# Second-layer attention-logit loop of the two-layer GATv2 kernel: all four edge additions on VectorE, and logits finished one trip late as in the first layer

A Trainium2 kernel in raw Bass, reviewed for correctness before it was run.

## The reference

~~~python
import numpy as np
import jax
import jax.numpy as jnp
def _softmax(x, axis=-1):
    return jax.nn.softmax(x, axis=axis)
def _gelu(x):
    return jax.nn.gelu(x, approximate=True)
def _silu(x):
    return jax.nn.silu(x)
def _sigmoid(x):
    return jax.nn.sigmoid(x)
def _layernorm(x, axis=-1, eps=1e-05):
    m = jnp.mean(x, axis=axis, keepdims=True)
    v = jnp.var(x, axis=axis, keepdims=True)
    return (x - m) / jnp.sqrt(v + eps)
def _scatter_add(tgt, idx, src, axis=0):
    return tgt.at[idx].add(src)
def _segment_sum(src, seg, n):
    return jax.ops.segment_sum(src, seg, n)
kernel_name = 'mk_gnn_preln_d1_gnn_r32_3dbe6e'
def setup_inputs(seed: int=0):
    np.random.seed(seed)
    _w = jnp.asarray
    def _rec_inputs():
        import jax
        import jax.numpy as jnp
        _gk = jax.random.key(seed)
        x = -0.000364 + 1 * jax.random.normal(jax.random.fold_in(_gk, 1), (625, 768), jnp.float32)
        src = jax.random.randint(jax.random.fold_in(_gk, 2), (20000,), 0, 625, jnp.int32)
        dst = jnp.minimum((625 * jax.random.uniform(jax.random.fold_in(_gk, 3), (20000,)) ** 2.0).astype(jnp.int32), 19999)
        _o = jnp.argsort(dst, stable=True)
        src = src[_o]
        dst = dst[_o]
        return (x, src, dst)
    x, src, dst = _rec_inputs()
    def _L0_gnn_setup():
        import jax, jax.numpy as jnp
        import numpy as np
        N, E, DIM, HEADS = (625, 10000, 768, 8)
        HD = DIM // HEADS
        EPS = 1e-05
        def layer_norm(x, w, b):
            mu = jnp.mean(x, axis=-1, keepdims=True)
            var = jnp.var(x, axis=-1, keepdims=True)
            return (x - mu) * jax.lax.rsqrt(var + EPS) * w + b
        def gatv2(x, src, dst, Ws, bs, Wd, bd, attn):
            H, D = attn.shape
            fs = (x @ Ws + bs).reshape(-1, H, D)
            fd = (x @ Wd + bd).reshape(-1, H, D)
            e = jax.nn.leaky_relu(fs[src] + fd[dst], 0.2)
            logits = jnp.einsum('ehd,hd->eh', e, attn)
            m = jax.ops.segment_max(logits, dst, num_segments=N)
            ex = jnp.exp(logits - m[dst])
            denom = jax.ops.segment_sum(ex, dst, num_segments=N)
            alpha = ex / denom[dst]
            out = jax.ops.segment_sum(alpha[:, :, None] * fs[src], dst, num_segments=N)
            return jax.nn.elu(out)
        key = jax.random.key(seed)
        ks = jax.random.split(key, 10)
        s = 1.0 / np.sqrt(DIM)
        return {'x': jax.random.normal(ks[0], (N, DIM), jnp.float32), 'src': jax.random.randint(ks[1], (E,), 0, N, jnp.int32), 'dst': jax.random.randint(ks[2], (E,), 0, N, jnp.int32), 'W1s': jax.random.normal(ks[3], (DIM, DIM), jnp.float32) * s, 'b1s': jnp.zeros((DIM,), jnp.float32), 'W1d': jax.random.normal(ks[4], (DIM, DIM), jnp.float32) * s, 'b1d': jnp.zeros((DIM,), jnp.float32), 'attn1': jax.random.normal(ks[5], (HEADS, HD), jnp.float32) * s, 'ln1_w': jnp.ones((DIM,), jnp.float32), 'ln1_b': jnp.zeros((DIM,), jnp.float32), 'Wos': jax.random.normal(ks[6], (DIM, DIM), jnp.float32) * s, 'bos': jnp.zeros((DIM,), jnp.float32), 'Wod': jax.random.normal(ks[7], (DIM, DIM), jnp.float32) * s, 'bod': jnp.zeros((DIM,), jnp.float32), 'attno': jax.random.normal(ks[8], (1, DIM), jnp.float32) * s, 'lno_w': jnp.ones((DIM,), jnp.float32), 'lno_b': jnp.zeros((DIM,), jnp.float32)}
    _L0_gnn_all = _L0_gnn_setup()
    _L0_gnn_in = {k: v for k, v in _L0_gnn_all.items() if k in ('W1s', 'b1s', 'W1d', 'b1d', 'attn1', 'ln1_w', 'ln1_b', 'Wos', 'bos', 'Wod', 'bod', 'attno', 'lno_w', 'lno_b')}
    del _L0_gnn_all
    return {'x': x, 'src': src, 'dst': dst, 'L0_gnn_W1s': _L0_gnn_in['W1s'], 'L0_gnn_b1s': _L0_gnn_in['b1s'], 'L0_gnn_W1d': _L0_gnn_in['W1d'], 'L0_gnn_b1d': _L0_gnn_in['b1d'], 'L0_gnn_attn1': _L0_gnn_in['attn1'], 'L0_gnn_ln1_w': _L0_gnn_in['ln1_w'], 'L0_gnn_ln1_b': _L0_gnn_in['ln1_b'], 'L0_gnn_Wos': _L0_gnn_in['Wos'], 'L0_gnn_bos': _L0_gnn_in['bos'], 'L0_gnn_Wod': _L0_gnn_in['Wod'], 'L0_gnn_bod': _L0_gnn_in['bod'], 'L0_gnn_attno': _L0_gnn_in['attno'], 'L0_gnn_lno_w': _L0_gnn_in['lno_w'], 'L0_gnn_lno_b': _L0_gnn_in['lno_b']}
def reference(x, src, dst, L0_gnn_W1s, L0_gnn_b1s, L0_gnn_W1d, L0_gnn_b1d, L0_gnn_attn1, L0_gnn_ln1_w, L0_gnn_ln1_b, L0_gnn_Wos, L0_gnn_bos, L0_gnn_Wod, L0_gnn_bod, L0_gnn_attno, L0_gnn_lno_w, L0_gnn_lno_b):
    import jax
    import jax.numpy as jnp
    def _L0_gnn_ref(x, src, dst, W1s, b1s, W1d, b1d, attn1, ln1_w, ln1_b, Wos, bos, Wod, bod, attno, lno_w, lno_b):
        import jax, jax.numpy as jnp
        import numpy as np
        N, E, DIM, HEADS = (625, 10000, 768, 8)
        HD = DIM // HEADS
        EPS = 1e-05
        def layer_norm(x, w, b):
            mu = jnp.mean(x, axis=-1, keepdims=True)
            var = jnp.var(x, axis=-1, keepdims=True)
            return (x - mu) * jax.lax.rsqrt(var + EPS) * w + b
        def gatv2(x, src, dst, Ws, bs, Wd, bd, attn):
            H, D = attn.shape
            fs = (x @ Ws + bs).reshape(-1, H, D)
            fd = (x @ Wd + bd).reshape(-1, H, D)
            e = jax.nn.leaky_relu(fs[src] + fd[dst], 0.2)
            logits = jnp.einsum('ehd,hd->eh', e, attn)
            m = jax.ops.segment_max(logits, dst, num_segments=N)
            ex = jnp.exp(logits - m[dst])
            denom = jax.ops.segment_sum(ex, dst, num_segments=N)
            alpha = ex / denom[dst]
            out = jax.ops.segment_sum(alpha[:, :, None] * fs[src], dst, num_segments=N)
            return jax.nn.elu(out)
        h = gatv2(x, src, dst, W1s, b1s, W1d, b1d, attn1).reshape(N, DIM)
        h = layer_norm(h + x, ln1_w, ln1_b)
        out = gatv2(h, src, dst, Wos, bos, Wod, bod, attno).reshape(N, DIM)
        return layer_norm(out, lno_w, lno_b)
    h = jnp.maximum(_layernorm(x, axis=-1), 0.0)
    x = x + _L0_gnn_ref(h, src, dst, L0_gnn_W1s, L0_gnn_b1s, L0_gnn_W1d, L0_gnn_b1d, L0_gnn_attn1, L0_gnn_ln1_w, L0_gnn_ln1_b, L0_gnn_Wos, L0_gnn_bos, L0_gnn_Wod, L0_gnn_bod, L0_gnn_attno, L0_gnn_lno_w, L0_gnn_lno_b)
    return x
_drawn_inputs = setup_inputs
def setup_inputs(seed=0):
    import zlib
    import numpy as np
    out = dict(_drawn_inputs(seed))
    spreads = {'L0_gnn_b1s': (0.0, 0.1),
     'L0_gnn_b1d': (0.0, 0.8),
     'L0_gnn_ln1_w': (1.0, 0.2),
     'L0_gnn_ln1_b': (0.0, 0.1),
     'L0_gnn_bos': (0.0, 0.1),
     'L0_gnn_bod': (0.0, 0.8),
     'L0_gnn_lno_w': (1.0, 0.2),
     'L0_gnn_lno_b': (0.0, 0.1)}
    factors = {'L0_gnn_W1d': 8.0, 'L0_gnn_attn1': 3.432}
    for name, (base, spread) in spreads.items():
        noise = np.random.default_rng([zlib.crc32(name.encode()), seed]).standard_normal(out[name].shape)
        drawn = base * np.exp(spread * noise) if base else spread * noise
        out[name] = jnp.asarray(drawn.astype(out[name].dtype))
    for name, factor in factors.items():
        out[name] = (out[name] * factor).astype(out[name].dtype)
    return out
~~~

## The kernel before

This version passed the check below.

Parts that the change does not touch are left out, as marked.

~~~python
import concourse.bass as bass
from concourse import mybir
from contextlib import ExitStack
def gnn_kernel(nc, x, src, dst, W1s, b1s, W1d, b1d, attn1, ln1_w, ln1_b,
               Wos, bos, Wod, bod, attno, lno_w, lno_b, out):
    f32, bf16, i32 = mybir.dt.float32, mybir.dt.bfloat16, mybir.dt.int32
    ALU, ACT, AX = mybir.AluOpType, mybir.ActivationFunctionType, mybir.AxisListType
    ds = bass.ds
    P = 128
    N, D = x.shape
    E = src.shape[0]
    NC = -(-N // P)
    NLAST = N - (NC - 1) * P
    KC = D // P
    H1 = attn1.shape[0]
    G = 4
    QT = -(-((E + (G - 1) * N) // G) // P)
    ROW = D + 8
    HALF = ROW // 2
    EP = 125
    ET = E // EP
    assert EP * ET == E and N <= NC * P and QT * P * G >= E
    LO = 32
    HI = NC * P // LO
    NEG = -1.0e30
    EPS = 1e-5
    RING = 3
    LOOPS = QT // RING
    ITEMS = QT + NC - 1
    src_sorted = nc.dram_tensor("src_sorted", [E + ET, 1], i32).ap()
    src_win = nc.dram_tensor("src_win", [E + 1, G], i32).ap()
    fs_table = [nc.dram_tensor(f"fs_table{l}", [NC * P, ROW], f32).ap() for l in range(2)]
    fd_table = [nc.dram_tensor(f"fd_table{l}", [NC * P, ROW], f32).ap() for l in range(2)]
    h_saved = nc.dram_tensor("h_saved", [P, NC * D], f32).ap()
    ctx = ExitStack()
    with ctx:
        def sb(name, shape, dt=f32):
            return ctx.enter_context(nc.sbuf_tensor(name, shape, dt))
        def sem(name):
            return ctx.enter_context(nc.semaphore(name))
# ... lines 41 to 64 left out
        ps = ctx.enter_context(nc.psum_tensor("ps", [P, 8, 512], f32))
# ... lines 66 to 123 left out
        joint = cx([NC, P])
        base = cx([NC, P])
        rank = cx([NC, P])
        pos_f = ch([1])
# ... lines 128 to 138 left out
        run = cz([2, NC])
        first = cz([2, NC])
        posn = cz([2, NC])
        posi = cz([2 * NC], i32)
# ... lines 143 to 156 left out
        def combine_views(H):
# ... lines 158 to 175 left out
            v["zrow"] = cg([512], bf16)
            return v
        wts = gflat[:, 0:2 * KC * D].rearrange("p (m k n) -> p m k n", m=2, k=KC)
        edges_in = sem("edges_in")
# ... lines 180 to 211 left out
        norm_ready = sem("norm_ready")
        h_stored = sem("h_stored")
        hT_mm = sem("hT_mm")
        hT_ready = sem("hT_ready")
        proj_mm = sem("proj_mm")
        proj_read = sem("proj_read")
        tbl_ready = sem("tbl_ready")
        tbl_stored = [sem(f"tbl_stored{k}") for k in range(4)]
        prep_done = sem("prep_done")
        idx_ready = [sem(f"idx_ready{l}") for l in range(2)]
        rows_in_a = [[sem(f"rows_in_a{l}_{r}") for r in range(RING)] for l in range(2)]
        rows_in_b = [[sem(f"rows_in_b{l}_{r}") for r in range(RING)] for l in range(2)]
        lin_step = [sem(f"lin_step{l}") for l in range(2)]
        lin_ready = [sem(f"lin_ready{l}") for l in range(2)]
        dlt_ready = [sem(f"dlt_ready{l}") for l in range(2)]
        exp_done = [sem(f"exp_done{l}") for l in range(2)]
        prod_ready = [sem(f"prod_ready{l}") for l in range(2)]
        sum_mm = [sem(f"sum_mm{l}") for l in range(2)]
        sum_saved = [sem(f"sum_saved{l}") for l in range(2)]
        seg_in = sem("seg_in")
        seg_mm = sem("seg_mm")
        z_added = [sem(f"z_added{l}") for l in range(2)]
        z_used = [sem(f"z_used{l}") for l in range(2)]
        loop_step = [sem(f"loop_step{l}") for l in range(2)]
        gmax_saved = [sem(f"gmax_saved{l}") for l in range(2)]
        w_arg = sem("w_arg")
        w_mm = sem("w_mm")
        w_ready = sem("w_ready")
        wT_ready = sem("wT_ready")
        comb_const = sem("comb_const")
        hot_ready = [sem(f"hot_ready{l}") for l in range(2)]
        item_mm = [sem(f"item_mm{l}") for l in range(2)]
        mean_ready = sem("mean_ready")
        elu_exp = sem("elu_exp")
        kept_in = sem("kept_in")
        y_ready = sem("y_ready")
        y_stored = sem("y_stored")
        heads = (H1, 1)
        params = ((W1s, b1s, W1d, b1d, attn1, ln1_w, ln1_b), (Wos, bos, Wod, bod, attno, lno_w, lno_b))
        class Link:
            def __init__(self, eng, s):
                self.eng, self.s, self.n = eng, s, 0
            def __call__(self, ins):
                self.need(self.note(ins))
            def note(self, ins):
                self.n += 1
                ins.then_inc(self.s, 1)
                return self.n
            def need(self, count):
                self.eng.wait_ge(self.s, count)
        def bc(ap, axis, n):
            v = ap.unsqueeze(axis)
            shape = list(v.shape)
            shape[axis] = n
            return v.to_broadcast(shape)
        def stored_target(l, k):
            per_layer = len([n for n in range(2 * NC) if n % 4 == k])
            return 16 * per_layer * (l + 1)
        def kept(c):
            return fflat[:, c * D:(c + 1) * D] if c < RING else zflat[:, (c - RING) * D:(c - RING + 1) * D]
        def gmx(l):
            return gmax[:, :, :] if l == 0 else gmax[:, :, :].rearrange("p t h -> p (t h)")[:, 0:QT].unsqueeze(2)
        block = ctx.enter_context(nc.Block())
        @block.sync
        def _(sp):
# ... lines 277 to 318 left out
            for l in range(2):
# ... lines 320 to 325 left out
                if l == 0:
# ... lines 327 to 329 left out
                    sp.dma_start(zflat[:, 0:(NC - RING) * D], h_saved[:, RING * D:NC * D]).then_inc(kept_in, 16)
                else:
                    sp.dma_start(fflat[:, 0:RING * D].rearrange("p (c d) -> p c d", c=RING),
                                 x[0:RING * P, :].rearrange("(c p) d -> p c d", p=P)).then_inc(kept_in, 16)
                    for c in range(RING, NC):
                        k = P if c < NC - 1 else NLAST
                        sp.dma_start(kept(c)[0:k, :], x[c * P:c * P + k, :]).then_inc(kept_in, 16)
                sp.wait_ge(item_mm[l], ITEMS)
# ... lines 338 to 342 left out
            for c in range(NC):
                k = P if c < NC - 1 else NLAST
                sp.wait_ge(y_ready, c + 1)
                sp.dma_start(out[c * P:c * P + k, :], xt[0:k, c, :]).then_inc(y_stored, 16)
            sp.wait_ge(y_stored, 16 * NC)
        @block.gpsimd
        def _(po):
            step = Link(po, pool_step)
            def take_wait(k=0):
                return nc.gpsimd.tensor_tensor(turn[:, k + 1:k + 2], turn[:, 0:1], turn[:, 0:1], ALU.add)
            step(nc.gpsimd.memset(turn[:, :], 0))
            step(nc.gpsimd.memset(dst_n[96:P, :], 1 << 20))
            nc.gpsimd.memset(srcwin[:, :], 0).then_inc(consts_ready, 1)
            step(nc.gpsimd.memset(ident[:, :], 0.0))
            step(nc.gpsimd.affine_select(out=ident[:, :], in_=ident[:, :], compare_op=ALU.not_equal, fill=1.0,
                                         base=0, pattern=[[-1, P]], channel_multiplier=1))
            step(nc.gpsimd.memset(spread[0:LO, :, :], 0.0))
            for r in range(P // LO):
                nc.gpsimd.affine_select(out=spread[0:LO, r, :], in_=spread[0:LO, r, :], compare_op=ALU.not_equal,
                                        fill=1.0, base=r * LO, pattern=[[-1, P]], channel_multiplier=1)
            step(nc.gpsimd.memset(ones, 1.0))
            for tri, op in ((tri_strict, ALU.is_gt), (tri_incl, ALU.is_ge)):
# ... lines 365 to 389 left out
            for t in range(QT):
                po.indirect_dma_start(srcq[:, t, :], None, src_win,
                                      bass.IndirectOffsetOnAxis(ap=e0i[:, t:t + 1], axis=0)).then_inc(srcq_in, 16)
            po.wait_ge(srcq_in, 16 * QT)
            def gathers(l, t, u, trip, first):
                if first:
                    for k in range(4):
# ... lines 397 to 408 left out
                for j in range(G):
# ... lines 410 to 412 left out
                    po.indirect_dma_start(gring[:, u, j, :], None, fs_table[l],
                                          bass.IndirectOffsetOnAxis(ap=slotidx[:, u, j:j + 1], axis=0))\
                        .then_inc((rows_in_a, rows_in_b)[j // 2][l][u], 16)
            def linear(l, t, u, trip):
                H = heads[l]
                po.wait_ge(rows_in_a[l][u], (trip + 1) * 48)
                po.wait_ge(rows_in_b[l][u], (trip + 1) * 32)
                nc.gpsimd.tensor_tensor(lin[:, u, :, 0:H], gring[:, u, :, D:D + H],
                                        bc(fring[:, u, D:D + H], 1, G), ALU.add).then_inc(lin_step[l], 1)
# ... lines 422 to 424 left out
                nc.gpsimd.tensor_tensor(lin[:, u, :, 0:H], lin[:, u, :, 0:H],
                                        bc(mk, 2, H), ALU.add).then_inc(lin_ready[l], 1)
            for l in range(2):
                gathers(l, 0, 0, 0, True)
# ... lines 429 to 447 left out
        def _(act):
# ... lines 449 to 458 left out
            def weigh(l, t, u):
                H = heads[l]
# ... lines 461 to 518 left out
        def _(ve):
# ... lines 520 to 544 left out
            def table(l, n):
                H = heads[l]
# ... lines 547 to 560 left out
                nc.vector.reduce_sum(tbl[:, k, D:D + H], tmp.rearrange("p (h d) -> p h d", h=H),
                                     axis=AX.X).then_inc(tbl_ready, 1)
                ve.wait_ge(tbl_ready, 2 * NC * l + n + 1)
            ve.wait_ge(edges_in, 64)
# ... lines 565 to 573 left out
            for c in range(NC):
                step.need(var_of(c))
                step(nc.vector.bn_aggr(mv[:, c, :], stats[:, c, :]))
            ts(rstd.unsqueeze(2), mv[:, :, 1:2], EPS, None, ALU.add).then_inc(var_ready, 1)
            ve.wait_ge(sd_ready, 1)
            step(nc.vector.reciprocal(rstd, rstd))
            nc.vector.scalar_tensor_tensor(shift, mv[:, :, 0], -1.0, rstd, ALU.mult, ALU.mult).then_inc(norm_ready, 1)
            tt(oh_hi[0:EP, :, :], bc(iota_lo[0:EP, 0:HI], 1, ET), bc(digitf[0:EP, 1, :], 2, HI),
               ALU.is_equal).then_inc(digits_ready, 1)
# ... lines 583 to 596 left out
            step(tt(run, run, tot, ALU.subtract))
            step(tt(first.rearrange("p a b -> p (a b)"), run.rearrange("p a b -> p (a b)"),
                    ps[:, 3, 0:2 * NC], ALU.add))
            step(tt(posn[:, 0, :], first[:, 1, :], cnt[:, 1, :], ALU.add))
            step(nc.vector.tensor_copy(posn[:, 1, :], first[:, 1, :]))
            ve.wait_ge(h_ready[0], NC)
            ve.wait_ge(flag_ready, 1)
            not_sorted = ve.value_load(flag[0:1, 0:1])
            with ve.If(not_sorted > 0):
                for c in range(NC):
                    ts(rank[:, c, :], ident[:, :], first[:, 0, c:c + 1], None, ALU.mult).then_inc(base_in, 1)
                ve.wait_ge(base_mm, 1)
                nc.vector.tensor_copy(base.rearrange("p a b -> p (a b)"), psf[:, 0:NC * P])\
                    .then_inc(base_in, 1)
                with ve.Fori(0, ET) as i:
# ... lines 612 to 614 left out
                    tt(jd, oh_lo[0:EP, ds(i, 1), :].to_broadcast([EP, HI, LO]),
                       bc(oh_hi[0:EP, ds(i, 1), :].rearrange("p a c -> p (a c)"), 2, LO), ALU.mult).then_inc(joint_ready, 1)
                    ve.wait_ge(joint_mm, i + 1)
                    flat = lambda v: v[0:EP, :, :].rearrange("p a b -> p (a b)")
                    tt(flat(rank), psf[0:EP, 0:NC * P], flat(base), ALU.add).then_inc(base_in, 1)
                    ve.wait_ge(base_in, NC + 2 + i * 7)
                    tt(flat(rank), flat(rank), flat(joint), ALU.mult).then_inc(base_in, 1)
                    ve.wait_ge(base_in, NC + 3 + i * 7)
                    nc.vector.reduce_sum(pos_f[0:EP, :], flat(rank), axis=AX.X).then_inc(base_in, 1)
                    ve.wait_ge(base_in, NC + 4 + i * 7)
                    nc.vector.tensor_copy(pos_i[0:EP, :], pos_f[0:EP, :]).then_inc(base_in, 1)
                    ve.wait_ge(base_in, NC + 5 + i * 7)
                    nc.vector.tensor_copy(src_c[0:EP, :], src_e[0:EP, ds(i, 1)]).then_inc(base_in, 1)
                    ve.wait_ge(base_in, NC + 6 + i * 7)
                    tt(base.rearrange("p a b -> p (a b)"), base.rearrange("p a b -> p (a b)"),
                       psf[:, 1024:1024 + NC * P], ALU.add).then_inc(base_in, 1)
                    ve.wait_ge(base_in, NC + 7 + i * 7)
# ... lines 632 to 643 left out
            step(nc.vector.tensor_copy(wB[:, :, 0, :], ohB[:, 0:NC, :]))
            step(tt(wB[:, :, 1, :], ohB[:, 0:NC, :], bc(cnt[:, 0, :], 2, QT), ALU.mult))
            step(tt(wB[:, :, 2, :], ohB[:, 0:NC, :], bc(cnt[:, 1, :], 2, QT), ALU.mult))
            tt(wB2, ohB[:, NC:2 * NC, :], bc(cnt[:, 0, :], 2, QT), ALU.mult).then_inc(prep_in, 1)
            ve.wait_ge(win_in, 32)
            for j in range(G):
# ... lines 650 to 662 left out
            step(tt(e0, qidx, q[:, 2, :], ALU.subtract))
            step(ts(e0, e0, float(G), None, ALU.mult))
            step(tt(e0, e0, q[:, 1, :], ALU.add))
            step(tt(left, q[:, 3, :], e0, ALU.subtract))
            ts(e0i, e0, float(E), None, ALU.min).then_inc(e0_ready, 1)
            table(0, 1)
            step(tt(mask[:, :, :], bc(iota4, 1, QT), bc(left, 2, G), ALU.is_ge))
            step(ts(mask[:, :, :], mask[:, :, :], NEG, None, ALU.mult))
            step(ts(posi[:, 0:NC], run[:, 1, :], float(QT * P - 1), None, ALU.min))
            step(ts(posi[:, 0:NC], posi[:, 0:NC], P.bit_length() - 1, None, ALU.logical_shift_right))
            step(nc.vector.tensor_copy(pdig[:, 0, 0:NC], posi[:, 0:NC]))
            step(tt(pdig[:, 0, 0:NC], pdig[:, 0, 0:NC], iota_lo[:, 0:NC], ALU.add))
            step(ts(chunkof[:, :], iota_lo[:, 0:ITEMS], pdig[:, 0, 1:2], None, ALU.is_ge))
            for c in range(2, NC):
                step(nc.vector.scalar_tensor_tensor(chunkof[:, :], iota_lo[:, 0:ITEMS], pdig[:, 0, c:c + 1],
                                                    chunkof[:, :], ALU.is_ge, ALU.add))
            step(nc.vector.tensor_copy(items[0:1, 1, 0:ITEMS], chunkof[0:1, :]))
            step(tt(items[0:1, 0, 0:ITEMS], iota_lo[0:1, 0:ITEMS], chunkof[0:1, :], ALU.subtract))
            pick(rel, dstq[:, :], float(P))
            nc.vector.memset(redu[:, :, :], 0.0).then_inc(prep_done, 1)
            def logits(l, t, u, trip, first=False):
                H = heads[l]
                late = l == 0
                per = 12 if late else 8
                base = t * per - (2 if late and not first else 0)
                k = [0]
                def mark(ins):
                    k[0] += 1
                    ins.then_inc(loop_step[l], 1)
                    return k[0]
                def need(count):
                    ve.wait_ge(loop_step[l], base + count)
                def add(j):
                    return mark(tt(z[:, j % 2, :], gring[:, u, j, 0:D], fring[:, u, 0:D], ALU.add))
                def weigh(j):
                    kw = dict(accum_out=redu[:, j, 0:1]) if l else {}
                    if j < G - 1:
                        return mark(nc.vector.scalar_tensor_tensor(z[:, j % 2, :], z[:, j % 2, :], 0.0, a08[:, :],
                                                                   ALU.max, ALU.mult, **kw))
                    halves = lambda v: v.rearrange("p (h n) -> p h n", h=2)
                    ve.wait_ge(z_added[l], t + 1)
                    nc.vector.scalar_tensor_tensor(halves(z[:, j % 2, :]), ps[:, 6:8, 0:D // 2], 0.0, halves(a08[:, :]),
                                                   ALU.max, ALU.mult, **kw).then_inc(z_used[l], 1)
                def total(j):
                    return mark(nc.vector.tensor_reduce(redu[:, j, :], z[:, j % 2, :].rearrange("p (h d) -> p h d", h=H),
                                                        axis=AX.X, op=ALU.add)) if l == 0 else k[0]
                ago = late and not first
                tl, ul = (t - 1, (u - 1) % RING) if late else (t, u)
                def logit():
                    ve.wait_ge(lin_ready[l], tl + 1)
                    return mark(tt(lgt[:, :, 0:H], redu[:, :, 0:H], lin[:, ul, :, 0:H], ALU.add))
                def largest():
                    return mark(nc.vector.tensor_reduce(mnow[:, 0:H], lgt[:, :, 0:H].rearrange("p g h -> p h g"),
                                                        axis=AX.X, op=ALU.max))
                ve.wait_ge(rows_in_a[l][u], (trip + 1) * 48)
                if ago:
                    need(0)
                a1 = add(1)
                if ago:
                    n_logit = logit()
                a0 = add(0)
                if ago:
                    need(n_logit)
                    n_max = largest()
                need(a1)
                b1 = weigh(1)
                if ago:
                    need(n_max)
                    finish(l, tl, ul)
                need(a0)
                b0 = weigh(0)
                if l == 0:
                    need(b1)
                    c1 = total(1)
                    need(b0)
                    c0 = total(0)
                else:
                    c0, c1 = b0, b1
                ve.wait_ge(rows_in_b[l][u], (trip + 1) * 32)
                if l == 0:
                    need(c0)
                    a2 = add(2)
                    weigh(3)
                else:
                    need(c1)
                    weigh(3)
                    need(c0)
                    a2 = add(2)
                need(a2)
                b2 = weigh(2)
                if l == 0:
                    ve.wait_ge(z_used[l], t + 1)
                    total(3)
                    need(b2)
                    total(2)
                else:
                    need(b2)
                    ve.wait_ge(z_used[l], t + 1)
                    need(logit())
                    need(largest())
                    finish(l, t, u)
                assert k[0] == per - (2 if late and first else 0)
            def finish(l, t, u):
                H = heads[l]
                tt(dlt[:, u, :, 0:H], lgt[:, :, 0:H], bc(mnow[:, 0:H], 1, G), ALU.subtract).then_inc(dlt_ready[l], 1)
                nc.vector.tensor_copy(gmx(l)[:, ds(t, 1), :].rearrange("p a h -> p (a h)"), mnow[:, 0:H])\
                    .then_inc(gmax_saved[l], 1)
            def segments(l):
                H = heads[l]
                cb = combine_views(H)
                T = QT
                ve.wait_ge(seg_mm, 3 * l + 1)
                step(nc.vector.tensor_copy(cb["mT"][0:T, :, :].rearrange("p h n -> p (h n)"), psf[0:T, 0:H * P]))
                step(nc.vector.tensor_copy(cb["dq"][0:T, :], ps[0:T, 2, 0:P]))
                dq = cb["dq"][0:T, :]
                brk = cb["brk"]
                b3 = brk[0:T, 0:H * P].rearrange("p (h n) -> p h n", h=H)
                step(nc.vector.memset(brk[0:T, :], 1.0))
                step(tt(b3[:, :, 1:P], bc(dq[:, 1:P], 1, H), bc(dq[:, 0:P - 1], 1, H), ALU.not_equal))
                step(ts(brk[0:T, :], brk[0:T, :], NEG, None, ALU.mult))
                fl = lambda v: v[0:T, :, :].rearrange("p h n -> p (h n)")
                step(nc.vector.tensor_tensor_scan(fl(cb["fwd"]), brk[0:T, 0:H * P], fl(cb["mT"]), NEG, ALU.add, ALU.max))
                step(nc.vector.tensor_tensor_scan(fl(cb["seg"])[:, ::-1], brk[0:T, 1:H * P + 1][:, ::-1],
                                                  fl(cb["fwd"])[:, ::-1], NEG, ALU.add, ALU.max))
                for k, at in ((0, 0), (1, P - 1)):
                    step(ts(cb["outer"][0:T, k, :], dq, dq[:, at:at + 1], NEG, ALU.not_equal, ALU.mult))
                    step(nc.vector.tensor_copy(cb["edge"][0:T, k, :], cb["seg"][0:T, :, at]))
                    last = nc.vector.tensor_copy(cb["edge"][0:T, 2 + k, :], dq[:, at:at + 1].to_broadcast([T, H]))
# ... lines 791 to 800 left out
                step(tt(link[0:H, 1:2 * T], fe(cb["dqe"])[:, 1:2 * T], fe(cb["dqe"])[:, 0:2 * T - 1], ALU.not_equal))
                step(ts(link[0:H, :], link[0:H, :], NEG, None, ALU.mult))
                step(nc.vector.tensor_tensor_scan(fe(cb["sf"]), link[0:H, 0:2 * T], fe(cb["val"]), NEG, ALU.add, ALU.max))
                nc.vector.tensor_tensor_scan(fe(cb["sm"])[:, ::-1], link[0:H, 1:2 * T + 1][:, ::-1],
                                             fe(cb["sf"])[:, ::-1], NEG, ALU.add, ALU.max).then_inc(seg_in, 1)
                ve.wait_ge(seg_mm, 3 * l + 3)
                step(nc.vector.tensor_copy(cb["back"][0:T, :, :].rearrange("p k h -> p (k h)"), ps[0:T, 4, 0:2 * H]))
                for k in range(2):
                    step(tt(cb["fwd"][0:T, :, :], bc(cb["outer"][0:T, k, :], 1, H), bc(cb["back"][0:T, k, :], 2, P), ALU.add))
                    step(tt(cb["seg"][0:T, :, :], cb["seg"][0:T, :, :], cb["fwd"][0:T, :, :], ALU.max))
                tt(cb["mT"][0:T, :, :], cb["mT"][0:T, :, :], cb["seg"][0:T, :, :], ALU.subtract).then_inc(w_arg, 1)
                ve.wait_ge(w_mm, l + 1)
# ... lines 813 to 817 left out
            def hot(l, i, u, first, scale_tile):
                H = heads[l]
                cb = combine_views(H)
                if scale_tile and l == 0:
                    row = vres[:, ds(i, 1), :].rearrange("p a n -> p (a n)")
                    wt = cb["w"][:, ds(i, 1), :].rearrange("p a h -> p (a h)")
                    fe = row[:, 0:D].rearrange("p (h d) -> p h d", h=H)
                    ve.wait_ge(w_ready, l + 1)
                    tt(fe, fe, bc(wt, 2, D // H), ALU.mult)
                    tt(row[:, D:ROW], row[:, D:ROW], wt, ALU.mult)
                if not first:
                    ve.wait_ge(item_mm[l], i - (RING - 1))
                ve.wait_ge(comb_const, 2 * l + 2)
                if l == 0:
                    last = ts(cb["hot"][:, u, :], cb["iota"], rel[:, ds(i, 1)], None, ALU.is_equal)
                else:
                    last = ts(cb["hot"][:, u, :], cb["iota"], rel[:, ds(i, 1)], wsel[:, ds(i, 1)],
                              ALU.is_equal, ALU.mult)
                last.then_inc(hot_ready[l], 1)
            def nodes(l):
                H = heads[l]
                ve.wait_ge(item_mm[l], ITEMS)
                dcol = psf[:, NC * D:NC * D + NC * 8].rearrange("p (c h) -> p c h", h=8)[:, :, 0:H]
                dn = den[:, :, 0:H]
                step(ts(dn, dcol, 1e-30, None, ALU.max))
                step(nc.vector.reciprocal(dn, dn))
                for c in range(NC):
                    pc = psf[:, c * D:(c + 1) * D].rearrange("p (h d) -> p h d", h=H)
                    tt(xt[:, c, :].rearrange("p (h d) -> p h d", h=H), pc, bc(dn[:, c, :], 2, D // H), ALU.mult)\
                        .then_inc(mean_ready, 1)
                if l == 0:
                    table_consts(1)
                ve.wait_ge(kept_in, (32, 32 + 16 * (1 + NC - RING))[l])
                for c in range(NC + 1):
                    b = c - 1
                    if c < NC:
                        v = xt[:, c, :]
                        ve.wait_ge(mean_ready, NC * l + c + 1)
                        ve.wait_ge(elu_exp, NC * l + c + 1)
                        now = step.note(nc.vector.scalar_tensor_tensor(v, v, 0.0, expneg[:, c, :], ALU.max, ALU.add))
                    if c:
                        w = xt[:, b, :]
                        ve.wait_ge(sd_ready, NC * l + b + 2)
                        ago = step.note(nc.vector.reciprocal(rstd[:, b:c], rstd[:, b:c]))
                    if c < NC:
                        step.need(now)
                        if l == 0:
                            now = step.note(nc.vector.scalar_tensor_tensor(v, v, -1.0, kept(c), ALU.add, ALU.add))
                        else:
                            now = step.note(ts(v, v, -1.0, None, ALU.add))
                    if c:
                        step.need(ago)
                        ago = step.note(ts(w, w, mv[:, b, 0:1], rstd[:, b:c], ALU.subtract, ALU.mult))
                    if c < NC:
                        step.need(now)
                        now = var_of(c)
                    if c:
                        ve.wait_ge(ln_in, 32 * (l + 1))
                        step.need(ago)
                        ago = step.note(tt(w, w, lnw, ALU.mult))
                    if c < NC:
                        step.need(now)
                        now = step.note(nc.vector.bn_aggr(mv[:, c, :], stats[:, c, :]))
                    if c:
                        step.need(ago)
                        if l == 0:
                            tt(ht[:, b, :], w, lnb, ALU.add).then_inc(h_ready[1], 1)
                        else:
                            ago = step.note(tt(w, w, lnb, ALU.add))
                    if c < NC:
                        step.need(now)
                        ts(rstd[:, c:c + 1], mv[:, c, 1:2], EPS, None, ALU.add).then_inc(var_ready, 1)
                    if c and l:
                        step.need(ago)
                        tt(w, w, kept(b), ALU.add).then_inc(y_ready, 1)
                    if l == 0 and c == NC - 2:
                        table(1, 0)
            for l in range(2):
                for n in range(1 if l else 2, 2 * NC):
                    table(l, n)
                for t in range(RING):
                    logits(l, t, t, 0, t == 0)
                with ve.Fori(1, LOOPS) as i:
                    for u in range(RING):
                        logits(l, i * RING + u, u, i)
                for t in range(LOOPS * RING, QT):
                    logits(l, t, t % RING, t // RING)
                if l == 0:
                    H, t, u, n = heads[l], QT - 1, (QT - 1) % RING, QT * 12 - 2
                    ve.wait_ge(loop_step[l], n)
                    ve.wait_ge(lin_ready[l], QT)
                    tt(lgt[:, :, 0:H], redu[:, :, 0:H], lin[:, u, :, 0:H], ALU.add).then_inc(loop_step[l], 1)
                    ve.wait_ge(loop_step[l], n + 1)
                    nc.vector.tensor_reduce(mnow[:, 0:H], lgt[:, :, 0:H].rearrange("p g h -> p h g"),
                                            axis=AX.X, op=ALU.max).then_inc(loop_step[l], 1)
                    ve.wait_ge(loop_step[l], n + 2)
                    finish(l, t, u)
                segments(l)
                for k in range(RING):
                    hot(l, k, k, True, True)
                with ve.Fori(1, LOOPS) as i:
                    for u in range(RING):
                        hot(l, i * RING + u, u, False, True)
                for k in range(LOOPS * RING, ITEMS):
                    hot(l, k, k % RING, False, k < QT)
                nodes(l)
        @block.tensor
        def _(te):
            mm = nc.tensor.matmul
            def transposes(l, c):
                te.wait_ge(h_ready[l], c + 1)
                if c >= 2:
                    te.wait_ge(hT_ready, NC * l + c - 1)
                for k in range(KC):
                    b = 2 * (c % 2) * 512 + k * P
                    last = nc.tensor.transpose(psf[:, b:b + P], ht[:, c, k * P:(k + 1) * P], ident[:, :])
                last.then_inc(hT_mm, 1)
            def project(l, n):
# ... lines 936 to 977 left out
                        mm(psf[0:m, at:at + 512], lhs, fj[:, 0:512], start=True, stop=True)
                        last = mm(psf[0:m, at + 512:at + NC * P], lhs, fj[:, 512:NC * P], start=True, stop=True)
                    last.then_inc(joint_mm, 1)
            with te.Else():
                te.wait_ge(flag_ready, 1)
            project(0, 1)
            te.wait_ge(prep_in, 3)
            for c in range(NC):
                mm(ps[:, 0, 0:3 * QT], ohA[:, c, :], wB[:, c, :, :].rearrange("p a b -> p (a b)"),
                   start=(c == 0), stop=(c == NC - 1))
            for c in range(NC):
                last = mm(ps[:, 1, 0:QT], ohA[:, NC + c, :], wB2[:, c, :], start=(c == 0), stop=(c == NC - 1))
            last.then_inc(prep_mm, 1)
            te.wait_ge(prep_in, 4)
            fi = imp.rearrange("p a b -> p (a b)")
            mm(ps[:, 2, 0:4 * QT], ones, fi, start=True, stop=True)
            mm(ps[:, 3, 0:4 * QT], tri_incl, fi, start=True, stop=True).then_inc(prep_mm, 1)
            project(0, 2)
            te.wait_ge(e0_ready, 1)
            transposes(0, 2)
            def add_rows(l, t, u, trip, first):
                te.wait_ge(rows_in_a[l][u], (trip + 1) * 48)
                te.wait_ge(rows_in_b[l][u], (trip + 1) * 32)
                if not first:
                    te.wait_ge(z_used[l], t)
                for hf in range(2):
                    at = slice(hf * (D // 2), (hf + 1) * (D // 2))
                    mm(ps[:, 6 + hf, 0:D // 2], ident[:, :], gring[:, u, G - 1, at], start=True, stop=False)
                    last = mm(ps[:, 6 + hf, 0:D // 2], ident[:, :], fring[:, u, at], start=False, stop=True)
                last.then_inc(z_added[l], 1)
            def sums(l, t, u, first):
                if not first:
                    te.wait_ge(sum_saved[l], t - (RING - 1))
                for j in range(G):
                    te.wait_ge(prod_ready[l], t * G + (j + 1))
                    for hf in range(2):
                        last = mm(ps[:, 2 * u + hf, 0:HALF], ident[:, :], gring[:, u, j, hf * HALF:(hf + 1) * HALF],
                                  start=(j == 0), stop=(j == G - 1), skip_group_check=True)
                    last.then_inc(sum_mm[l], 1)
            def item_trip(l, i0, n):
                tiles, chunks = (nc.values_load_multi_w_load_instructions(
                    items[0:1, k, ds(i0, n)], engines=(mybir.EngineType.PE,), min_val=0, max_val=most,
                    skip_runtime_bounds_check_because="the items are made on the chip within these bounds")[1]
                    for k, most in ((0, QT - 1), (1, NC - 1)))
                for u in range(n):
                    item(l, i0 + u, u, tiles[u], chunks[u])
            def item(l, i, u, T, C):
                cb = combine_views(heads[l])
                te.wait_ge(hot_ready[l], i + 1)
                te.wait_ge(comb_const, 2 * l + 2)
                row = vres[:, ds(T, 1), :].rearrange("p a n -> p (a n)")
                third = D // 3
                for k in range(3):
                    mm(psf[:, ds(C * D + k * third, third)], cb["hot"][:, u, :], row[:, k * third:(k + 1) * third],
                       start=False, stop=False, skip_group_check=True)
                dn = row[:, D:ROW] if l == 0 else row[:, D + 1:D + 2]
                mm(psf[:, ds(C * 8 + NC * D, dn.shape[1])], cb["hot"][:, u, :], dn,
                   start=False, stop=False, skip_group_check=True).then_inc(item_mm[l], 1)
            for l in range(2):
                H = heads[l]
                if l:
                    transposes(l, 0)
                for n in range((3, 0)[l], 2 * NC):
                    project(l, n)
                    if n % 2 == 0 and n // 2 + 1 < NC:
                        transposes(l, n // 2 + 1)
                te.wait_ge(proj_read, 2 * NC * (l + 1))
                assert QT % RING
                add_rows(l, 0, 0, 0, True)
                for t in range(RING):
# ... lines 1048 to 1085 left out
_INS = ['x', 'src', 'dst', 'L0_gnn_W1s', 'L0_gnn_b1s', 'L0_gnn_W1d', 'L0_gnn_b1d', 'L0_gnn_attn1', 'L0_gnn_ln1_w',
        'L0_gnn_ln1_b', 'L0_gnn_Wos', 'L0_gnn_bos', 'L0_gnn_Wod', 'L0_gnn_bod', 'L0_gnn_attno', 'L0_gnn_lno_w',
        'L0_gnn_lno_b']
def kernel(**inputs):
# ... lines 1090 to 1095 left out
    for name in _INS:
        a = _np.ascontiguousarray(inputs[name])
        arrays[f"in_{name}_dram"] = a
        args.append(nc.dram_tensor(f"in_{name}_dram", a.shape, _mybir.dt.from_np(a.dtype), kind="ExternalInput").ap())
    out = nc.dram_tensor("out_0_dram", inputs['x'].shape, _mybir.dt.float32, kind="ExternalOutput").ap()
    gnn_kernel(nc, *args, out)
    r = _run(nc, [arrays], core_ids=[0])
    return r.results[0]["out_0_dram"]
~~~

## The change

The second layer used to add the fourth gathered row on TensorE through PSUM banks 6 and 7, and waited out a serial logit, max and subtract chain at the end of every trip. The change moves that fourth addition to VectorE. It also defers each trip's logit, max and subtract into the next trip, so that their latency hides behind the next additions, as the first layer already does. The per-trip mark counts become `PER = (12, 10)`, both layers share one drain after the loop, and `z_added` and `z_used` become single semaphores that only layer 0 uses.

~~~diff
--- before.py
+++ after.py
@@ -229,10 +229,10 @@
         sum_mm = [sem(f"sum_mm{l}") for l in range(2)]
         sum_saved = [sem(f"sum_saved{l}") for l in range(2)]
         seg_in = sem("seg_in")
         seg_mm = sem("seg_mm")
-        z_added = [sem(f"z_added{l}") for l in range(2)]
-        z_used = [sem(f"z_used{l}") for l in range(2)]
+        z_added = sem("z_added")
+        z_used = sem("z_used")
         loop_step = [sem(f"loop_step{l}") for l in range(2)]
         gmax_saved = [sem(f"gmax_saved{l}") for l in range(2)]
         w_arg = sem("w_arg")
         w_mm = sem("w_mm")
@@ -246,8 +246,9 @@
         kept_in = sem("kept_in")
         y_ready = sem("y_ready")
         y_stored = sem("y_stored")
         heads = (H1, 1)
+        PER = (12, 10)
         params = ((W1s, b1s, W1d, b1d, attn1, ln1_w, ln1_b), (Wos, bos, Wod, bod, attno, lno_w, lno_b))
         class Link:
             def __init__(self, eng, s):
                 self.eng, self.s, self.n = eng, s, 0
@@ -681,11 +682,10 @@
             pick(rel, dstq[:, :], float(P))
             nc.vector.memset(redu[:, :, :], 0.0).then_inc(prep_done, 1)
             def logits(l, t, u, trip, first=False):
                 H = heads[l]
-                late = l == 0
-                per = 12 if late else 8
-                base = t * per - (2 if late and not first else 0)
+                per = PER[l]
+                base = t * per - (0 if first else 2)
                 k = [0]
                 def mark(ins):
                     k[0] += 1
                     ins.then_inc(loop_step[l], 1)
@@ -695,20 +695,20 @@
                 def add(j):
                     return mark(tt(z[:, j % 2, :], gring[:, u, j, 0:D], fring[:, u, 0:D], ALU.add))
                 def weigh(j):
                     kw = dict(accum_out=redu[:, j, 0:1]) if l else {}
-                    if j < G - 1:
+                    if j < G - 1 or l:
                         return mark(nc.vector.scalar_tensor_tensor(z[:, j % 2, :], z[:, j % 2, :], 0.0, a08[:, :],
                                                                    ALU.max, ALU.mult, **kw))
                     halves = lambda v: v.rearrange("p (h n) -> p h n", h=2)
-                    ve.wait_ge(z_added[l], t + 1)
+                    ve.wait_ge(z_added, t + 1)
                     nc.vector.scalar_tensor_tensor(halves(z[:, j % 2, :]), ps[:, 6:8, 0:D // 2], 0.0, halves(a08[:, :]),
-                                                   ALU.max, ALU.mult, **kw).then_inc(z_used[l], 1)
+                                                   ALU.max, ALU.mult, **kw).then_inc(z_used, 1)
                 def total(j):
                     return mark(nc.vector.tensor_reduce(redu[:, j, :], z[:, j % 2, :].rearrange("p (h d) -> p h d", h=H),
-                                                        axis=AX.X, op=ALU.add)) if l == 0 else k[0]
-                ago = late and not first
-                tl, ul = (t - 1, (u - 1) % RING) if late else (t, u)
+                                                        axis=AX.X, op=ALU.add))
+                ago = not first
+                tl, ul = t - 1, (u - 1) % RING
                 def logit():
                     ve.wait_ge(lin_ready[l], tl + 1)
                     return mark(tt(lgt[:, :, 0:H], redu[:, :, 0:H], lin[:, ul, :, 0:H], ALU.add))
                 def largest():
@@ -735,34 +735,29 @@
                     need(b1)
                     c1 = total(1)
                     need(b0)
                     c0 = total(0)
-                else:
-                    c0, c1 = b0, b1
-                ve.wait_ge(rows_in_b[l][u], (trip + 1) * 32)
-                if l == 0:
+                    ve.wait_ge(rows_in_b[l][u], (trip + 1) * 32)
                     need(c0)
                     a2 = add(2)
                     weigh(3)
-                else:
-                    need(c1)
-                    weigh(3)
-                    need(c0)
-                    a2 = add(2)
-                need(a2)
-                b2 = weigh(2)
-                if l == 0:
-                    ve.wait_ge(z_used[l], t + 1)
+                    need(a2)
+                    b2 = weigh(2)
+                    ve.wait_ge(z_used, t + 1)
                     total(3)
                     need(b2)
                     total(2)
                 else:
-                    need(b2)
-                    ve.wait_ge(z_used[l], t + 1)
-                    need(logit())
-                    need(largest())
-                    finish(l, t, u)
-                assert k[0] == per - (2 if late and first else 0)
+                    ve.wait_ge(rows_in_b[l][u], (trip + 1) * 32)
+                    need(b1)
+                    a3 = add(3)
+                    need(b0)
+                    a2 = add(2)
+                    need(a3)
+                    weigh(3)
+                    need(a2)
+                    weigh(2)
+                assert k[0] == per - (2 if first else 0)
             def finish(l, t, u):
                 H = heads[l]
                 tt(dlt[:, u, :, 0:H], lgt[:, :, 0:H], bc(mnow[:, 0:H], 1, G), ALU.subtract).then_inc(dlt_ready[l], 1)
                 nc.vector.tensor_copy(gmx(l)[:, ds(t, 1), :].rearrange("p a h -> p (a h)"), mnow[:, 0:H])\
@@ -901,18 +896,17 @@
                     for u in range(RING):
                         logits(l, i * RING + u, u, i)
                 for t in range(LOOPS * RING, QT):
                     logits(l, t, t % RING, t // RING)
-                if l == 0:
-                    H, t, u, n = heads[l], QT - 1, (QT - 1) % RING, QT * 12 - 2
-                    ve.wait_ge(loop_step[l], n)
-                    ve.wait_ge(lin_ready[l], QT)
-                    tt(lgt[:, :, 0:H], redu[:, :, 0:H], lin[:, u, :, 0:H], ALU.add).then_inc(loop_step[l], 1)
-                    ve.wait_ge(loop_step[l], n + 1)
-                    nc.vector.tensor_reduce(mnow[:, 0:H], lgt[:, :, 0:H].rearrange("p g h -> p h g"),
-                                            axis=AX.X, op=ALU.max).then_inc(loop_step[l], 1)
-                    ve.wait_ge(loop_step[l], n + 2)
-                    finish(l, t, u)
+                H, u, n = heads[l], (QT - 1) % RING, QT * PER[l] - 2
+                ve.wait_ge(loop_step[l], n)
+                ve.wait_ge(lin_ready[l], QT)
+                tt(lgt[:, :, 0:H], redu[:, :, 0:H], lin[:, u, :, 0:H], ALU.add).then_inc(loop_step[l], 1)
+                ve.wait_ge(loop_step[l], n + 1)
+                nc.vector.tensor_reduce(mnow[:, 0:H], lgt[:, :, 0:H].rearrange("p g h -> p h g"),
+                                        axis=AX.X, op=ALU.max).then_inc(loop_step[l], 1)
+                ve.wait_ge(loop_step[l], n + 2)
+                finish(l, QT - 1, u)
                 segments(l)
                 for k in range(RING):
                     hot(l, k, k, True, True)
                 with ve.Fori(1, LOOPS) as i:
@@ -995,17 +989,19 @@
             project(0, 2)
             te.wait_ge(e0_ready, 1)
             transposes(0, 2)
             def add_rows(l, t, u, trip, first):
+                if l:
+                    return
                 te.wait_ge(rows_in_a[l][u], (trip + 1) * 48)
                 te.wait_ge(rows_in_b[l][u], (trip + 1) * 32)
                 if not first:
-                    te.wait_ge(z_used[l], t)
+                    te.wait_ge(z_used, t)
                 for hf in range(2):
                     at = slice(hf * (D // 2), (hf + 1) * (D // 2))
                     mm(ps[:, 6 + hf, 0:D // 2], ident[:, :], gring[:, u, G - 1, at], start=True, stop=False)
                     last = mm(ps[:, 6 + hf, 0:D // 2], ident[:, :], fring[:, u, at], start=False, stop=True)
-                last.then_inc(z_added[l], 1)
+                last.then_inc(z_added, 1)
             def sums(l, t, u, first):
                 if not first:
                     te.wait_ge(sum_saved[l], t - (RING - 1))
                 for j in range(G):
~~~

## The check

The check is the build for the chip, then a run in the instruction-level simulator with its race detector on. The run must end, and the outputs must be finite and agree with the reference within bounds. The ways it can end:

A. it passes
B. a data race: two accesses to the same memory (SBUF, PSUM or DRAM) that nothing orders, a PSUM bank conflict among them
C. a semaphore race: a wait that different increments can meet, or an increment or clear that is not ordered with a wait and can change what the wait sees
D. deadlock or hang: instructions wait on each other for ever, whether the build finds the cycle, the simulator stops, or the run times out
E. NaN or inf turns up in an output or on the way
F. wrong values: finite, but they differ from the reference by more than the check allows
G. a read of memory that was never written or still holds another tile's data, or an access out of bounds
H. the build refuses the kernel: no space, an operand or instruction that the hardware rules do not allow, or a check of the builder such as low-precision accumulation
I. the chip stops the program with an error

## The review, before the run

**Mark counts on `loop_step`.** Layer 1's first trip marks add 1, add 0, weigh 1, weigh 0, add 3, add 2, weigh 3 and weigh 2, which is 8. Later trips add `logit()` and `largest()`, which makes 10.
- `base = t * per - (0 if first else 2)` gives 8 at t=1 and 18 at t=2, exactly the marks made so far.
- E=20000, N=625 and G=4 give QT=43 and LOOPS=14, with t=42 left over. The drain waits for `QT * PER[l] - 2` = 428, then 429 and 430.
- Layer 0 still marks 10 on the first trip and 12 afterwards, because its `weigh(3)` increments `z_used` instead. Its drain starts at 514.

**`redu`.** Trip t's `logit()` reads what trip t-1's accumulators wrote. `need(0)` waits for every earlier mark, `weigh(2)` and `weigh(3)` included. The first overwrite is `weigh(1)`, which follows `need(n_logit)`.

**`z`, two slots.**
- Slot 1 goes add 1, weigh 1, `need(b1)`, add 3, `need(a3)`, weigh 3.
- Slot 0 goes add 0, weigh 0, `need(b0)`, add 2, `need(a2)`, weigh 2.
- The next trip's `need(0)` closes both slots. On trip 0 the earlier users of `zflat` are VectorE reads in `nodes(0)`, after `kept_in`.

**`lgt` and `mnow`.** `finish` follows `need(n_max)`. The next overwrite comes one trip later, behind that trip's `need(0)`, the pattern that already passed in layer 0.

**`gring` and `fring`.** VectorE now reads `gring[:, u, 3]`, after `rows_in_b` reaches `(trip + 1) * 32`; `fring` and rows 0 and 1 are covered by `rows_in_a` at 48 per trip. ScalarE's in-place products must follow `dlt_ready` for trip t. That increment now comes in trip t+1, behind `need(0)`, so all four additions are complete. TensorE no longer waits on `rows_in_*` in layer 1. `sums` still waits on `prod_ready`, which chains back through `dlt_ready` to VectorE's waits on both row semaphores.

**`dlt` and `lin` rings.** `finish(l, tl, ul)` writes slot `(u - 1) % RING`. Trip t-1's rows have already arrived, and reuse of that ring slot rests on the work of t-4 being over. `logit()` waits for `lin_ready >= t` and reads `lin[:, ul]`; the drain waits for QT. A later `linear` must wait for newly gathered rows, which come after this trip's sums.

**Deadlock.** `finish(t)` now needs the rows of t+1. With a ring of three, that slot was last used by t-2, so the gather need not wait for trip t. Layer 0 already runs with this dependence. The removed `add_rows` only takes away waits, and the `z_added` increments that layer 1 no longer waits on.

**PSUM.** Layer 1 leaves banks 6 and 7 idle during the loop, and `sums` uses banks 0 to 5. Layer 0's last VectorE read of banks 6 and 7 in the loop precedes the last `dlt_ready`, and hence the last `prod_ready` that TensorE waits on before the combine stage.

**`z_added` and `z_used`.** Every visible use is layer 0 only: `if j < G - 1 or l`, the `if l == 0:` branch of `logits` and the early return in `add_rows`. The counts are still t+1 and t.

**Build and names.** `late` has no remaining use. `c0` and `c1` live only in the layer 0 branch. `gmx(l)[:, ds(t, 1), :]` takes t-1 as a loop expression, as layer 0 did. The operands of `add(3)` have the same shapes as the other additions.

**Numerics.** The logit is the same sum: the `lin` part plus max(z,0) weighted by `a08`. One row moves from an fp32 identity matmul to an fp32 VectorE addition. Every `redu[:, j, 0:1]` is rewritten each trip.

**Least trusted place.** Parts of `gathers`, the sync block's waits before the `kept` loads, and the tail of the TensorE loop are not visible. A wait there on `loop_step[1]` built on 8 marks per trip would fire early and race. A leftover `z_used[l]` would fail the build. The natural waits there are `dlt_ready` or later, and these still come with `finish` or follow it.

Chances: A 0.85, B 0.05, C 0.01, D 0.03, E 0.01, F 0.02, G 0.01, H 0.015, I 0.005.

Forecast: A

## The result

The version passed the check.

## Which parts matter

Each of these was run through the same check:

- the change without its part at lines 905 to 999 (from `if l == 0:`) of the kernel before: failed with a data race ("RaceCondition: Single-core race (core 0) / WRITE(gring) without proper synchronization with prior op READ(gring) which is PE instruction #1215, but this WRITE is only synchronized with PE instructions through #1214. / Prior Instruction I-4644 :  PE Matmult wait:S[rows_in_b1_0]>=32 out=[dt.float32@ps_set+3072:[[4096, 128], [1, 384]]] in=[dt.float32@gring_set+2328:[[9312, 128], [1, 384]], dt.float32@ident_set:[[128, 128], [1, 128]]] start_tensor_calc=True stop_tensor_calc=False tile_size=(128, 128) tile_position=(0, 0) ")

## Why

The version passed the build and the simulated run with the race detector on. One run with a part left out bears directly on one of the places below; the rest is read from the code.

**The PE read of `gring` in layer 1.** `weigh(3)` used to wait on `z_added[l]` before VectorE went on to `dlt_ready`. That wait ordered TensorE's read of the fourth row before whatever rewrites `gring` after `dlt_ready`. With `if j < G - 1 or l:`, layer 1 never waits on `z_added`, so the read has to go too or be ordered by some other wait. `if l:` / `return` at the head of `add_rows` removes it.

The run without the part at lines 905 to 999 shows this. The operand `gring_set+2328` is row 3 of slot 0, since 3 × 776 = 2328. The output `ps_set+3072` is bank 6, since 6 × 512 = 3072. The wait `S[rows_in_b1_0]>=32` is layer 1, slot 0, trip 0. The racing read is therefore the first matmul of `add_rows` at t=0 in layer 1.

The message does not name the writer. The row is read back by `sums` after `prod_ready`, so the product step that follows `dlt_ready` is the likely one. A regather of the slot would be expected to follow the `sums` matmuls, which come later in TensorE's order than the instruction named. This is an inference, because those lines are left out.

**Single semaphores.** Layer 0 leaves `z_added` and `z_used` at 43. Had layer 1 kept `te.wait_ge(z_used, t)`, every value up to 42 would already be met and would order nothing. Sharing is safe because layer 1 no longer touches either.

**Mark counts.** Layer 1 marks 8 on the first trip and 10 afterwards. `base = t * per - (0 if first else 2)` gives 8 at t=1 and 18 at t=2, the marks made by then. Without the 2, `need(0)` at t=1 would wait for 10 while only 8 exist, and VectorE, the only engine seen to raise this count, would wait on itself (not run). Leaving the old 8 in `PER` would stop the build at `assert k[0] == per - (2 if first else 0)` (not run).

**`z` slots.** `need(b1)` precedes `add(3)` and `need(b0)` precedes `add(2)`, so each slot is reused only after its in-place product is complete. The next trip's `need(0)` covers the last two products, and with them the four accumulators in `redu` that `logit()` reads. Dropping either `need` would leave an overwrite on the same engine with no semaphore (not run).

**One trip late.** `finish(l, tl, ul)` takes slot and step from t-1, and `logit()` waits for `lin_ready` at `tl + 1`, that is t. Using `u` in place of `ul` would pair one trip's maxima with another's slot (not run). The trip left over is finished by the shared drain, which waits for 43 × 10 − 2 = 428, then 429 and 430.

**What is not settled.** The run also left out layer 1's drain. Without it the last trip's `dlt_ready` would never come, which should strand the readers of that trip. The race was reported first, so no run shows the drain's need by itself. No run tests the ring of `dlt` and `lin` separately, and parts of `gathers` and of ScalarE's loop are left out.

## On a chip

Nothing shown ran on a chip, so neither device correctness nor any gain in time is established. The Trainium skill's SBUF page says a VectorE instruction with two SBUF inputs contends with GpSimd instructions that read SBUF; the added `add(3)` is one such instruction per trip in layer 1, and `weigh(3)` becomes another, since it now reads `z` where it read PSUM. Their cost was not measured.

## The review in hindsight

The forecast was right. Three steps carried it: counting the marks as 8 and then 10 against `base`, tracing both `z` slots through their `need` calls, and finding that every visible use of `z_added` and `z_used` belongs to layer 0.

One sentence, right in its conclusion about deadlock, says too little about data races: "The removed `add_rows` only takes away waits." `add_rows` also held two TensorE reads of the fourth row of `gring`, and `ve.wait_ge(z_added[l], t + 1)` was what ordered them before the rewrite that follows `dlt_ready`. Once layer 1 lost that wait, with no other put in its place, the early return became a requirement. The run with that part left out failed on exactly this read.

The review had the pieces: it traced the `gring` products to `dlt_ready` and noted the early return. It did not join them into the reason why the two edits must go together. That does not alter the conclusion about the full change.

## What to carry to other kernels

When work moves from one engine to another, list the reads that the old engine did as well as its result, and find which wait kept those reads ahead of the next writer. If the consumer's wait goes, the producer's reads must go with it or be ordered by another wait; the run that kept the TensorE matmul and dropped VectorE's wait on it was a data race on the input buffer. Where a semaphore is merged over two phases and not cleared between them, check that the second phase either does not wait on it at all or counts on from the first phase's total, as `ve.wait_ge(seg_mm, 3 * l + 1)` does, because the first phase's total already meets waits that start again from zero.
